# A change to a kernel

A Trainium2 kernel in Tile. Each change is traced through the code before it is run; then its result is given, and at the end why.

## The reference

~~~python
import numpy as np
import jax
import jax.numpy as jnp
def _softmax(x, axis=-1):
    return jax.nn.softmax(x, axis=axis)
def _gelu(x):
    return jax.nn.gelu(x, approximate=True)
def _silu(x):
    return jax.nn.silu(x)
def _sigmoid(x):
    return jax.nn.sigmoid(x)
def _layernorm(x, axis=-1, eps=1e-05):
    m = jnp.mean(x, axis=axis, keepdims=True)
    v = jnp.var(x, axis=axis, keepdims=True)
    return (x - m) / jnp.sqrt(v + eps)
def _scatter_add(tgt, idx, src, axis=0):
    return tgt.at[idx].add(src)
def _segment_sum(src, seg, n):
    return jax.ops.segment_sum(src, seg, n)
kernel_name = 'mk_xattn_ffn_d1_seqx_r4_dacac5'
def setup_inputs(seed: int=0):
    np.random.seed(seed)
    _w = jnp.asarray
    def _rec_inputs():
        import jax
        import jax.numpy as jnp
        _rk = jax.random.key(seed)
        x = 7.22e-05 + 1 * jax.random.normal(jax.random.fold_in(_rk, 1), (16, 128, 512), jnp.float32)
        _lenS = 128 - jax.random.randint(jax.random.fold_in(_rk, 7), (16,), 0, max(1, 128 // 4) + 1, jnp.int32)
        _lenS2 = 128 - jax.random.randint(jax.random.fold_in(_rk, 8), (16,), 0, max(1, 128 // 4) + 1, jnp.int32)
        _ctx_512P = jax.random.normal(jax.random.fold_in(_rk, 11), (16, 16, 128), jnp.float32)
        _ctx_512c = jax.random.dirichlet(jax.random.fold_in(_rk, 511), 0.3 * jnp.ones((16,), jnp.float32), (16, 128))
        _ctx_512t = jnp.einsum('bsk,bkd->bsd', _ctx_512c, _ctx_512P)
        _ctx_512t = _ctx_512t * jax.lax.rsqrt(jnp.mean(jnp.square(_ctx_512t)) + 1e-12) * 0.953939
        ctx_512 = -0.000514642 + 1.00011 * (_ctx_512t + 0.3 * jax.random.normal(jax.random.fold_in(_rk, 611), (16, 128, 128), jnp.float32))
        return (x, ctx_512)
    x, ctx_512 = _rec_inputs()
    def _L0_xattn_setup():
        import jax, jax.numpy as jnp
        import numpy as np
        import math
        NUM_Q_HEADS = 32
        NUM_KV_HEADS = 8
        key = jax.random.key(seed)
        k1, k2, k3 = jax.random.split(key, 3)
        B, S, E = (2, 512, 512)
        kv_E = NUM_KV_HEADS * (E // NUM_Q_HEADS)
        q = jax.random.normal(k1, (B, S, E), dtype=jnp.float32)
        k = jax.random.normal(k2, (B, S, kv_E), dtype=jnp.float32)
        v = jax.random.normal(k3, (B, S, kv_E), dtype=jnp.float32)
        return {'q': q, 'k': k, 'v': v}
    _L0_xattn_all = _L0_xattn_setup()
    _L0_xattn_in = {k: v for k, v in _L0_xattn_all.items() if k in ()}
    del _L0_xattn_all
    def _L0_ffn_setup():
        import jax, jax.numpy as jnp
        import numpy as np
        from jax import lax
        TOP_K = 8
        N_GROUP = 8
        TOPK_GROUP = 4
        SCALING = 2.5
        def _gate(x_flat, gate_weight, e_bias):
            T = x_flat.shape[0]
            E = gate_weight.shape[0]
            logits = x_flat @ gate_weight.T
            scores = jax.nn.sigmoid(logits)
            sfc = scores + e_bias
            grp = sfc.reshape(T, N_GROUP, E // N_GROUP)
            group_scores = lax.top_k(grp, 2)[0].sum(-1)
            _, gidx = lax.top_k(group_scores, TOPK_GROUP)
            rows = jnp.arange(T)[:, None]
            group_mask = jnp.zeros((T, N_GROUP), sfc.dtype).at[rows, gidx].set(1.0)
            score_mask = jnp.repeat(group_mask, E // N_GROUP, axis=1)
            masked = jnp.where(score_mask > 0, sfc, 0.0)
            _, tidx = lax.top_k(masked, TOP_K)
            tw = jnp.take_along_axis(scores, tidx, axis=1)
            tw = tw / (tw.sum(-1, keepdims=True) + 1e-20)
            tw = tw * SCALING
            return (tidx, tw)
        key = jax.random.key(seed)
        ks = jax.random.split(key, 9)
        B, S, D, I, E = (1, 256, 512, 256, 32)
        s = 0.02
        return {'hidden_states': jax.random.normal(ks[0], (B, S, D), jnp.float32), 'gate_weight': jax.random.normal(ks[1], (E, D), jnp.float32) * s, 'e_bias': jnp.zeros((E,), jnp.float32), 'w1': jax.random.normal(ks[2], (E, I, D), jnp.float32) * s, 'w2': jax.random.normal(ks[3], (E, D, I), jnp.float32) * s, 'w3': jax.random.normal(ks[4], (E, I, D), jnp.float32) * s, 'shared_w1': jax.random.normal(ks[5], (I, D), jnp.float32) * s, 'shared_w2': jax.random.normal(ks[6], (D, I), jnp.float32) * s, 'shared_w3': jax.random.normal(ks[7], (I, D), jnp.float32) * s}
    _L0_ffn_all = _L0_ffn_setup()
    _L0_ffn_in = {k: v for k, v in _L0_ffn_all.items() if k in ('gate_weight', 'e_bias', 'w1', 'w2', 'w3', 'shared_w1', 'shared_w2', 'shared_w3')}
    del _L0_ffn_all
    return {'x': x, 'ctx_512': ctx_512, 'L0_ffn_gate_weight': _L0_ffn_in['gate_weight'], 'L0_ffn_e_bias': _L0_ffn_in['e_bias'], 'L0_ffn_w1': _L0_ffn_in['w1'], 'L0_ffn_w2': _L0_ffn_in['w2'], 'L0_ffn_w3': _L0_ffn_in['w3'], 'L0_ffn_shared_w1': _L0_ffn_in['shared_w1'], 'L0_ffn_shared_w2': _L0_ffn_in['shared_w2'], 'L0_ffn_shared_w3': _L0_ffn_in['shared_w3']}
def reference(x, ctx_512, L0_ffn_gate_weight, L0_ffn_e_bias, L0_ffn_w1, L0_ffn_w2, L0_ffn_w3, L0_ffn_shared_w1, L0_ffn_shared_w2, L0_ffn_shared_w3):
    import jax
    import jax.numpy as jnp
    def _L0_xattn_ref(q, k, v):
        import jax, jax.numpy as jnp
        import numpy as np
        import math
        NUM_Q_HEADS = 32
        NUM_KV_HEADS = 8
        B, S, E = q.shape
        H, KV = (NUM_Q_HEADS, NUM_KV_HEADS)
        D = E // H
        G = H // KV
        scale = math.sqrt(D)
        qh = q.reshape(B, S, KV, G, D).transpose(0, 2, 3, 1, 4)
        kh = k.reshape(B, S, KV, D).transpose(0, 2, 1, 3)
        vh = v.reshape(B, S, KV, D).transpose(0, 2, 1, 3)
        scores = jnp.einsum('bkgsd,bktd->bkgst', qh, kh) / scale
        weights = jax.nn.softmax(scores, axis=-1)
        out = jnp.einsum('bkgst,bktd->bkgsd', weights, vh)
        return out.transpose(0, 3, 1, 2, 4).reshape(B, S, E)
    def _L0_ffn_ref(hidden_states, gate_weight, e_bias, w1, w2, w3, shared_w1, shared_w2, shared_w3):
        import jax, jax.numpy as jnp
        import numpy as np
        from jax import lax
        TOP_K = 8
        N_GROUP = 8
        TOPK_GROUP = 4
        SCALING = 2.5
        def _gate(x_flat, gate_weight, e_bias):
            T = x_flat.shape[0]
            E = gate_weight.shape[0]
            logits = x_flat @ gate_weight.T
            scores = jax.nn.sigmoid(logits)
            sfc = scores + e_bias
            grp = sfc.reshape(T, N_GROUP, E // N_GROUP)
            group_scores = lax.top_k(grp, 2)[0].sum(-1)
            _, gidx = lax.top_k(group_scores, TOPK_GROUP)
            rows = jnp.arange(T)[:, None]
            group_mask = jnp.zeros((T, N_GROUP), sfc.dtype).at[rows, gidx].set(1.0)
            score_mask = jnp.repeat(group_mask, E // N_GROUP, axis=1)
            masked = jnp.where(score_mask > 0, sfc, 0.0)
            _, tidx = lax.top_k(masked, TOP_K)
            tw = jnp.take_along_axis(scores, tidx, axis=1)
            tw = tw / (tw.sum(-1, keepdims=True) + 1e-20)
            tw = tw * SCALING
            return (tidx, tw)
        B, S, D = hidden_states.shape
        E = w1.shape[0]
        x = hidden_states.reshape(-1, D)
        T = x.shape[0]
        tidx, tw = _gate(x, gate_weight, e_bias)
        rows = jnp.arange(T)[:, None]
        comb = jnp.zeros((T, E), x.dtype).at[rows, tidx].set(tw)
        g = jnp.einsum('td,eid->tei', x, w1)
        u = jnp.einsum('td,eid->tei', x, w3)
        a = jax.nn.silu(g) * u
        routed = jnp.einsum('tei,edi,te->td', a, w2, comb)
        sh = jax.nn.silu(x @ shared_w1.T) * (x @ shared_w3.T) @ shared_w2.T
        out = routed + sh
        return out.reshape(B, S, D)
    x = x + _L0_xattn_ref(_layernorm(x, axis=-1), ctx_512, ctx_512)
    x = x + _L0_ffn_ref(_layernorm(x, axis=-1), L0_ffn_gate_weight, L0_ffn_e_bias, L0_ffn_w1, L0_ffn_w2, L0_ffn_w3, L0_ffn_shared_w1, L0_ffn_shared_w2, L0_ffn_shared_w3)
    return x
~~~

## The kernel

This version passes the check below.

~~~python
from contextlib import ExitStack
import concourse.bass as bass
import concourse.tile as tile
from concourse import mybir
from concourse.bass import ts
from concourse.masks import make_identity
from concourse._compat import with_exitstack
F32 = mybir.dt.float32
AF = mybir.ActivationFunctionType
ALU = mybir.AluOpType
AX = mybir.AxisListType
PSUM = bass.MemoryType.PSUM
P = 128
EPS = 1e-5
HD = 16
G = 4
NG = 8
TOPK_GROUP = 4
SCALING = 2.5
LOWEST = -3.4e38
@with_exitstack
def tile_xattn_moe(
    ctx: ExitStack,
    tc: tile.TileContext,
    x: bass.AP,
    c: bass.AP,
    cT: bass.AP,
    gwT: bass.AP,
    e_bias: bass.AP,
    w1: bass.AP,
    w3: bass.AP,
    w2: bass.AP,
    sw1: bass.AP,
    sw3: bass.AP,
    sw2: bass.AP,
    out: bass.AP,
):
    nc = tc.nc
    B, S, D = x.shape
    E, _, ND, I = w1.shape
    NI = I // P
    KV = D // HD // G
    NT = B
    NTB = NT // 4
    TB = 512
    GE = E // NG
    const = ctx.enter_context(tc.tile_pool(name="const", bufs=1))
    xpool = ctx.enter_context(tc.tile_pool(name="xp", bufs=1))
    xnp = ctx.enter_context(tc.tile_pool(name="xnp", bufs=3))
    wp = ctx.enter_context(tc.tile_pool(name="wp", bufs=2))
    ps_tr = ctx.enter_context(tc.tile_pool(name="ps_tr", bufs=1, space=PSUM))
    ident = const.tile([P, P], F32, name="ident")
    make_identity(nc, ident)
    xs = [xpool.tile([P, D], F32, tag=f"x{b}", name=f"x{b}") for b in range(B)]
    xnT = [
        xpool.tile([P, ND, TB], F32, tag=f"xnT{k}", name=f"xnT{k}") for k in range(NTB)
    ]
    def layernorm_stats(b, mv):
        st = xnp.tile([P, 6], F32, tag="st", name="st")
        nc.vector.bn_stats(st, xs[b])
        nc.vector.bn_aggr(mv[:, b, :], st)
    def layernorm_rstd(mv, rstd):
        ve = xnp.tile([P, B], F32, tag="ve", name="ve")
        nc.vector.tensor_scalar(ve, mv[:, :, 1], EPS, None, ALU.add)
        sd = xnp.tile([P, B], F32, tag="sd", name="sd")
        nc.scalar.activation(sd, ve, AF.Sqrt)
        r0 = xnp.tile([P, B], F32, tag="r0", name="r0")
        nc.vector.reciprocal(r0, sd)
        h = xnp.tile([P, B], F32, tag="h", name="h")
        nc.vector.tensor_tensor(h, r0, r0, ALU.mult)
        nc.vector.tensor_tensor(h, h, ve, ALU.mult)
        nc.vector.tensor_scalar(h, h, -0.5, 1.5, ALU.mult, ALU.add)
        nc.vector.tensor_tensor(rstd, r0, h, ALU.mult)
    def normalized_T(b, mv, rstd, dst):
        xn = xnp.tile([P, D], F32, tag="xn", name="xn")
        nc.vector.tensor_scalar(
            xn, xs[b], mv[:, b, 0:1], rstd[:, b : b + 1], ALU.subtract, ALU.mult
        )
        tr = ps_tr.tile([P, ND, P], F32, tag="tr", name="tr")
        for k in range(ND):
            nc.tensor.transpose(tr[:, k, :], xn[:, ts(k, P)], ident)
        nc.scalar.copy(dst, tr)
    wtiles = {}
    def load_weights(e):
        a, g, o = (sw1, sw3, sw2) if e < 0 else (w1[e], w3[e], w2[e])
        t1 = wp.tile([P, ND, I], F32, tag="w1", name="w1t")
        nc.sync.dma_start(t1, a)
        t3 = wp.tile([P, ND, I], F32, tag="w3", name="w3t")
        nc.sync.dma_start(t3, g)
        t2 = wp.tile([P, NI, D], F32, tag="w2", name="w2t")
        nc.sync.dma_start(t2, o)
        wtiles[e] = (t1, t3, t2)
    with ExitStack() as ph:
        kpool = ph.enter_context(tc.tile_pool(name="kp", bufs=1))
        ap2 = ph.enter_context(tc.tile_pool(name="ap2", bufs=2))
        ap3 = ph.enter_context(tc.tile_pool(name="ap3", bufs=3))
        ps_sc = ph.enter_context(tc.tile_pool(name="ps_sc", bufs=3, space=PSUM))
        ps_pT = ph.enter_context(tc.tile_pool(name="ps_pT", bufs=2, space=PSUM))
        ps_o = ph.enter_context(tc.tile_pool(name="ps_o", bufs=2, space=PSUM))
        NKB = 3
        kbds = []
        for i in range(NKB):
            kb = kpool.tile([P, ND, 2 * G, P], F32, tag=f"kbd{i}", name=f"kbd{i}")
            (nc.gpsimd if i else nc.vector).memset(kb, 0.0)
            kbds.append(kb)
        cn = kpool.tile([P, B, KV * HD], F32, name="cn")
        def load_keys(b):
            src = cT[b].rearrange("(n k d) t -> d k n t", n=ND, k=2)
            for j in range(2 * G):
                nc.sync.dma_start(
                    kbds[b % NKB][j * HD : (j + 1) * HD, :, j, :], src[:, j // G]
                )
        for b in range(B):
            nc.sync.dma_start(xs[b], x[b])
            if b == 3:
                load_keys(0)
                nc.sync.dma_start(cn[:, 0:4, :], c[0:4].rearrange("b t e -> t b e"))
        for b in range(4, B, 4):
            nc.sync.dma_start(
                cn[:, b : b + 4, :], c[b : b + 4].rearrange("b t e -> t b e")
            )
        mv1 = const.tile([P, B, 2], F32, name="mv1")
        rstd1 = const.tile([P, B], F32, name="rstd1")
        for b in range(B):
            layernorm_stats(b, mv1)
        layernorm_rstd(mv1, rstd1)
        qTs, vas, scs, pTs, os = {}, {}, {}, {}, {}
        def prepare(b):
            if b + 1 < B:
                load_keys(b + 1)
            va = ap3.tile([P, KV, HD + 1], F32, tag="va", name="va")
            nc.gpsimd.memset(va[:, :, HD : HD + 1], 1.0)
            nc.gpsimd.tensor_copy(
                va[:, :, 0:HD], cn[:, b, :].rearrange("p (k d) -> p k d", d=HD)
            )
            qT = ap2.tile([P, ND, P], F32, tag="qT", name="qT")
            normalized_T(b, mv1, rstd1, qT)
            qTs[b], vas[b] = qT, va
        def scores(b, k):
            sc = ps_sc.tile([P, G, P], F32, tag="sc", name="sc")
            nc.tensor.matmul(
                sc,
                lhsT=qTs[b][:, k // 2, :],
                rhs=kbds[b % NKB][:, k // 2, (k % 2) * G : (k % 2 + 1) * G, :],
                start=True,
                stop=True,
            )
            mx = ap3.tile([P, G], F32, tag="mx", name="mx")
            nc.vector.tensor_reduce(mx, sc, AX.X, ALU.max)
            ex = ap3.tile([P, G, P], F32, tag="ex", name="ex")
            nc.vector.tensor_tensor(
                ex, sc, mx.unsqueeze(2).to_broadcast([P, G, P]), ALU.subtract
            )
            nc.scalar.activation(ex, ex, AF.Exp, scale=1.0 / HD**0.5)
            scs[b, k] = ex
        def transposed(b, k):
            ex = scs.pop((b, k))
            pp = ps_pT.tile([P, G, P], F32, tag="pp", name="pp")
            for g in range(G):
                nc.tensor.transpose(pp[:, g, :], ex[:, g, :], ident)
            pT = ap3.tile([P, G, P], F32, tag="pT", name="pT")
            nc.scalar.copy(pT, pp)
            pTs[b, k] = pT
        HK = KV // 2
        def values(b, k):
            pT = pTs.pop((b, k))
            if k % HK == 0:
                os[b] = ps_o.tile([P, HK, G, HD + 1], F32, tag="o", name="o")
            o = os[b]
            for g in range(G):
                nc.tensor.matmul(
                    o[:, k % HK, g, :],
                    lhsT=pT[:, g, :],
                    rhs=vas[b][:, k, :],
                    start=True,
                    stop=True,
                )
            if k % HK == HK - 1:
                of = o.rearrange("p k g e -> p (k g) e")
                ri = ap2.tile([P, HK * G], F32, tag="ri", name="ri")
                nc.vector.reciprocal(ri, of[:, :, HD])
                at = ap2.tile([P, HK * G, HD], F32, tag="at", name="at")
                nc.vector.tensor_tensor(
                    at,
                    of[:, :, 0:HD],
                    ri.unsqueeze(2).to_broadcast([P, HK * G, HD]),
                    ALU.mult,
                )
                half = xs[b][:, ts(k // HK, HK * G * HD)]
                nc.gpsimd.tensor_tensor(
                    half, half, at.rearrange("p h d -> p (h d)"), ALU.add
                )
        items = [(b, k) for b in range(B) for k in range(KV)]
        prepare(0)
        for i in range(len(items) + 3):
            if i < len(items):
                b, k = items[i]
                if k == KV // 2 and b + 1 < B:
                    prepare(b + 1)
                scores(b, k)
            if 0 <= i - 2 < len(items):
                transposed(*items[i - 2])
            if 0 <= i - 3 < len(items):
                values(*items[i - 3])
    gw = const.tile([P, ND, E], F32, name="gw")
    nc.sync.dma_start(gw, gwT)
    eb = const.tile([P, E], F32, name="eb")
    nc.sync.dma_start(eb, e_bias.to_broadcast([P, E]))
    load_weights(-1)
    load_weights(0)
    tri = const.tile([P, NG, NG], F32, name="tri")
    nc.gpsimd.memset(tri, 0.0)
    for i in range(1, NG):
        nc.gpsimd.memset(tri[:, i, 0:i], 1.0)
    ps_gate = ctx.enter_context(tc.tile_pool(name="ps_gate", bufs=1, space=PSUM))
    mv2 = const.tile([P, B, 2], F32, name="mv2")
    rstd2 = const.tile([P, B], F32, name="rstd2")
    for b in range(B):
        layernorm_stats(b, mv2)
    layernorm_rstd(mv2, rstd2)
    lg = ps_gate.tile([P, NT, E], F32, name="lg")
    for b in range(B):
        cols = ts(b % 4, P)
        normalized_T(b, mv2, rstd2, xnT[b // 4][:, :, cols])
        for k in range(ND):
            nc.tensor.matmul(
                lg[:, b, :],
                lhsT=xnT[b // 4][:, k, cols],
                rhs=gw[:, k, :],
                start=(k == 0),
                stop=(k == ND - 1),
            )
    comb = const.tile([P, NT, E], F32, name="comb")
    def route():
        with tc.tile_pool(name="rt", bufs=1) as rt:
            def new(shape, name):
                return rt.tile(shape, F32, tag=name, name=name)
            sg = new([P, NT, E], "sg")
            nc.scalar.activation(sg, lg, AF.Sigmoid)
            sf = new([P, NT, E], "sf")
            nc.vector.tensor_tensor(
                sf, sg, eb.unsqueeze(1).to_broadcast([P, NT, E]), ALU.add
            )
            NQ = NT * NG
            pair = sf.rearrange("p t (q a r) -> p (t q a) r", a=2, r=2)
            hi = new([P, NQ, 2], "hi")
            lo = new([P, NQ, 2], "lo")
            nc.vector.tensor_tensor(
                hi.rearrange("p q a -> p (q a)"), pair[:, :, 0], pair[:, :, 1], ALU.max
            )
            nc.vector.tensor_tensor(
                lo.rearrange("p q a -> p (q a)"), pair[:, :, 0], pair[:, :, 1], ALU.min
            )
            top = new([P, NQ], "top")
            nc.vector.tensor_tensor(top, hi[:, :, 0], hi[:, :, 1], ALU.max)
            s1 = new([P, NQ], "s1")
            nc.vector.tensor_tensor(s1, hi[:, :, 0], hi[:, :, 1], ALU.min)
            s2 = new([P, NQ], "s2")
            nc.vector.tensor_tensor(s2, lo[:, :, 0], lo[:, :, 1], ALU.max)
            nc.vector.tensor_tensor(s1, s1, s2, ALU.max)
            gs = new([P, NT, NG], "gs")
            nc.vector.tensor_tensor(gs.rearrange("p t q -> p (t q)"), top, s1, ALU.add)
            full = [P, NT, NG, NG]
            gj = gs.unsqueeze(2).to_broadcast(full)
            gi = gs.unsqueeze(3).to_broadcast(full)
            gt = new(full, "gt")
            nc.vector.tensor_tensor(gt, gj, gi, ALU.is_gt)
            eq = new(full, "eq")
            nc.vector.tensor_tensor(eq, gj, gi, ALU.is_equal)
            nc.vector.tensor_tensor(
                eq, eq, tri.unsqueeze(1).to_broadcast(full), ALU.mult
            )
            nc.vector.tensor_tensor(gt, gt, eq, ALU.add)
            gm = new([P, NQ], "gm")
            nc.vector.tensor_reduce(
                gm, gt.rearrange("p t i j -> p (t i) j"), AX.X, ALU.add
            )
            nc.vector.tensor_scalar(gm, gm, TOPK_GROUP - 0.5, None, ALU.is_lt)
            ms = new([P, NT, E], "ms")
            nc.vector.tensor_tensor(
                ms.rearrange("p t (q r) -> p (t q) r", r=GE),
                sf.rearrange("p t (q r) -> p (t q) r", r=GE),
                gm.unsqueeze(2).to_broadcast([P, NQ, GE]),
                ALU.mult,
            )
            nc.vector.tensor_scalar(ms, ms, 0.0, None, ALU.add)
            t8 = new([P, NT, 8], "t8")
            rp = new([P, NT, E], "rp")
            for t in range(NT):
                nc.vector.max(t8[:, t, :], ms[:, t, :])
                nc.vector.match_replace(rp[:, t, :], t8[:, t, :], ms[:, t, :], LOWEST)
            nc.vector.tensor_tensor(rp, rp, ms, ALU.is_lt)
            nc.vector.tensor_tensor(rp, rp, sg, ALU.mult)
            sm = new([P, NT], "sm")
            nc.vector.tensor_reduce(sm, rp, AX.X, ALU.add)
            nc.vector.tensor_scalar(sm, sm, 1e-20, None, ALU.add)
            nc.vector.reciprocal(sm, sm)
            nc.vector.tensor_tensor(
                comb, rp, sm.unsqueeze(2).to_broadcast([P, NT, E]), ALU.mult
            )
            nc.vector.tensor_scalar(comb, comb, SCALING, None, ALU.mult)
    fp = ctx.enter_context(tc.tile_pool(name="fp", bufs=3))
    ps_g = ctx.enter_context(tc.tile_pool(name="ps_g", bufs=2, space=PSUM))
    ps_u = ctx.enter_context(tc.tile_pool(name="ps_u", bufs=2, space=PSUM))
    ps_y = ctx.enter_context(tc.tile_pool(name="ps_y", bufs=2, space=PSUM))
    acts = {}
    def up(e, k):
        t1, t3, _ = wtiles[e]
        a = fp.tile([P, NI, TB], F32, tag="a", name="a")
        for i in range(NI):
            g = ps_g.tile([P, TB], F32, tag="g", name="g")
            u = ps_u.tile([P, TB], F32, tag="u", name="u")
            for w, acc in ((t1, g), (t3, u)):
                for d in range(ND):
                    nc.tensor.matmul(
                        acc,
                        lhsT=w[:, d, ts(i, P)],
                        rhs=xnT[k][:, d, :],
                        start=(d == 0),
                        stop=(d == ND - 1),
                    )
            sl = fp.tile([P, TB], F32, tag="sl", name="sl")
            nc.scalar.activation(sl, g, AF.Silu)
            nc.vector.tensor_tensor(a[:, i, :], sl, u, ALU.mult)
        acts[e, k] = a
    def down(e, k):
        a = acts.pop((e, k))
        t2 = wtiles[e][2]
        for j in range(4):
            b = 4 * k + j
            y = ps_y.tile([P, D], F32, tag="y", name="y")
            for i in range(NI):
                nc.tensor.matmul(
                    y,
                    lhsT=a[:, i, ts(j, P)],
                    rhs=t2[:, i, :],
                    start=(i == 0),
                    stop=(i == NI - 1),
                )
            if e < 0:
                nc.vector.tensor_tensor(xs[b], y, xs[b], ALU.add)
            else:
                nc.vector.scalar_tensor_tensor(
                    xs[b], y, comb[:, b, e : e + 1], xs[b], ALU.mult, ALU.add
                )
            if e == E - 1:
                nc.sync.dma_start(out[b], xs[b])
    steps = [(e, k) for e in range(-1, E) for k in range(NTB)]
    for n in range(len(steps) + 1):
        if n < len(steps):
            e, k = steps[n]
            up(e, k)
        if n == 0:
            route()
        if n > 0:
            e, k = steps[n - 1]
            down(e, k)
            if k == NTB - 1 and e + 2 < E:
                load_weights(e + 2)
def kernel(
    x,
    ctx_512,
    L0_ffn_gate_weight,
    L0_ffn_e_bias,
    L0_ffn_w1,
    L0_ffn_w2,
    L0_ffn_w3,
    L0_ffn_shared_w1,
    L0_ffn_shared_w2,
    L0_ffn_shared_w3,
):
    import numpy as np
    import concourse.bacc as bacc
    from concourse.bass_utils import run_bass_kernel_spmd
    def rows_inner(w):
        w = np.asarray(w)
        *lead, rows, k = w.shape
        w = w.reshape(*lead, rows, k // P, P)
        n = len(lead)
        return np.ascontiguousarray(w.transpose(*range(n), n + 2, n + 1, n))
    c = np.ascontiguousarray(ctx_512)
    ins = {
        "x": np.ascontiguousarray(x),
        "c": c,
        "cT": np.ascontiguousarray(c.transpose(0, 2, 1)),
        "gwT": rows_inner(L0_ffn_gate_weight),
        "e_bias": np.ascontiguousarray(L0_ffn_e_bias).reshape(1, -1),
        "w1": rows_inner(L0_ffn_w1),
        "w3": rows_inner(L0_ffn_w3),
        "w2": rows_inner(L0_ffn_w2),
        "sw1": rows_inner(L0_ffn_shared_w1),
        "sw3": rows_inner(L0_ffn_shared_w3),
        "sw2": rows_inner(L0_ffn_shared_w2),
    }
    nc = bacc.Bacc("TRN2", target_bir_lowering=False, num_devices=1)
    arrays, args = {}, []
    for name, a in ins.items():
        arrays[f"in_{name}_dram"] = a
        args.append(
            nc.dram_tensor(
                f"in_{name}_dram", a.shape, mybir.dt.from_np(a.dtype), kind="ExternalInput"
            ).ap()
        )
    args.append(
        nc.dram_tensor("out_0_dram", ins["x"].shape, F32, kind="ExternalOutput").ap()
    )
    with tile.TileContext(nc) as tc:
        tile_xattn_moe(tc, *args)
    r = run_bass_kernel_spmd(nc, [arrays], core_ids=[0])
    return r.results[0]["out_0_dram"]
~~~

## The check

Each version is built for the chip and then run in the instruction-level simulator with its race detector on. The run must end, and the outputs must be finite and agree with the reference within bounds. A version can fail by a data race, a semaphore race, a deadlock, NaN or inf, wrong values, a read of memory that it has not written, or a refusal by the build. The simulator fills memory that was never written with NaN and refuses most reads of bytes that still belong to an earlier tile. Tile gives a tile its slot at its first write; tiles of one tag take their slots in the order in which the code first writes them, while other ready work may be reordered; a deadlock over slots is found when the kernel is built.

## Change 1, to the kernel above

~~~diff
--- before.py
+++ after.py
@@ -1,4 +1,4 @@
-from contextlib import ExitStack
+from contextlib import ExitStack, nullcontext
 import concourse.bass as bass
 import concourse.tile as tile
 from concourse import mybir
@@ -6,10 +6,13 @@
 from concourse.masks import make_identity
 from concourse._compat import with_exitstack
 F32 = mybir.dt.float32
+F16 = mybir.dt.float16
+I32 = mybir.dt.int32
 AF = mybir.ActivationFunctionType
 ALU = mybir.AluOpType
 AX = mybir.AxisListType
 PSUM = bass.MemoryType.PSUM
+DRAM = bass.MemoryType.DRAM
 P = 128
 EPS = 1e-5
 HD = 16
@@ -18,6 +21,8 @@
 TOPK_GROUP = 4
 SCALING = 2.5
 LOWEST = -3.4e38
+TOPK = 8
+NW = 3
 @with_exitstack
 def tile_xattn_moe(
     ctx: ExitStack,
@@ -44,10 +49,11 @@
     NTB = NT // 4
     TB = 512
     GE = E // NG
+    NQT = 160
     const = ctx.enter_context(tc.tile_pool(name="const", bufs=1))
     xpool = ctx.enter_context(tc.tile_pool(name="xp", bufs=1))
     xnp = ctx.enter_context(tc.tile_pool(name="xnp", bufs=3))
-    wp = ctx.enter_context(tc.tile_pool(name="wp", bufs=2))
+    dram = ctx.enter_context(tc.tile_pool(name="dram", bufs=1, space=DRAM))
     ps_tr = ctx.enter_context(tc.tile_pool(name="ps_tr", bufs=1, space=PSUM))
     ident = const.tile([P, P], F32, name="ident")
     make_identity(nc, ident)
@@ -80,16 +86,7 @@
         for k in range(ND):
             nc.tensor.transpose(tr[:, k, :], xn[:, ts(k, P)], ident)
         nc.scalar.copy(dst, tr)
-    wtiles = {}
-    def load_weights(e):
-        a, g, o = (sw1, sw3, sw2) if e < 0 else (w1[e], w3[e], w2[e])
-        t1 = wp.tile([P, ND, I], F32, tag="w1", name="w1t")
-        nc.sync.dma_start(t1, a)
-        t3 = wp.tile([P, ND, I], F32, tag="w3", name="w3t")
-        nc.sync.dma_start(t3, g)
-        t2 = wp.tile([P, NI, D], F32, tag="w2", name="w2t")
-        nc.sync.dma_start(t2, o)
-        wtiles[e] = (t1, t3, t2)
+        return xn
     with ExitStack() as ph:
         kpool = ph.enter_context(tc.tile_pool(name="kp", bufs=1))
         ap2 = ph.enter_context(tc.tile_pool(name="ap2", bufs=2))
@@ -206,22 +203,81 @@
     nc.sync.dma_start(gw, gwT)
     eb = const.tile([P, E], F32, name="eb")
     nc.sync.dma_start(eb, e_bias.to_broadcast([P, E]))
-    load_weights(-1)
-    load_weights(0)
     tri = const.tile([P, NG, NG], F32, name="tri")
     nc.gpsimd.memset(tri, 0.0)
     for i in range(1, NG):
         nc.gpsimd.memset(tri[:, i, 0:i], 1.0)
-    ps_gate = ctx.enter_context(tc.tile_pool(name="ps_gate", bufs=1, space=PSUM))
+    wp = ctx.enter_context(tc.tile_pool(name="wp", bufs=1))
+    wup = [wp.tile([P, 2, ND, I], F32, name=f"wup{r}") for r in range(NW)]
+    wdn = [wp.tile([P, NI, D], F32, name=f"wdn{r}") for r in range(NW)]
+    sup = wp.tile([P, 2, ND, I], F32, name="sup")
+    sdn = wp.tile([P, NI, D], F32, name="sdn")
+    nc.sync.dma_start(sup[:, 0], sw1)
+    nc.sync.dma_start(sup[:, 1], sw3)
+    nc.sync.dma_start(sdn, sw2)
+    rows = dram.tile([NT * P, D + E], F32, name="rows")
+    ps_gu = ctx.enter_context(tc.tile_pool(name="ps_gu", bufs=2, space=PSUM))
+    ps_y = ctx.enter_context(tc.tile_pool(name="ps_y", bufs=2, space=PSUM))
+    early = ctx.enter_context(ExitStack())
+    ps_rt = early.enter_context(tc.tile_pool(name="ps_rt", bufs=1, space=PSUM))
+    rc = ctx.enter_context(tc.tile_pool(name="rc", bufs=1))
+    ints = early.enter_context(tc.tile_pool(name="ints", bufs=2))
+    def iota(shape, pattern, base, mult, dtype, name):
+        i = ints.tile(shape, I32, tag="i", name="i")
+        nc.gpsimd.iota(i, pattern, base=base, channel_multiplier=mult)
+        f = rc.tile(shape, dtype, name=name)
+        nc.gpsimd.tensor_copy(f, i)
+        return f
+    slot_r = iota([P, P], [[1, P]], 0, 0, F16, "slot_r")
+    tile_q = iota([P, NQT], [[1, NQT]], 0, 0, F16, "tile_q")
+    expert = iota([P, E], [[1, E]], 0, 0, F32, "expert")
+    expert_p = iota([E, P], [[0, P]], 0, 1, F16, "expert_p")
+    token1 = iota([P, NT], [[P, NT]], 1, 1, F32, "token1")
+    slot_r1 = iota([P, P], [[1, P]], 1, 0, F16, "slot_r1")
+    ident16 = rc.tile([P, P], F16, name="ident16")
+    nc.gpsimd.tensor_copy(ident16, ident)
+    token_e = rc.tile([P, 2, E, E], F16, name="token_e")
+    for b in range(2):
+        nc.gpsimd.iota(
+            token_ei := ints.tile([P, E, E], I32, tag="i", name="i"),
+            [[0, E], [0, E]],
+            base=1 + b * P,
+            channel_multiplier=1,
+        )
+        nc.gpsimd.tensor_copy(token_e[:, b], token_ei)
+        nc.gpsimd.affine_select(
+            token_e[:, b],
+            token_e[:, b],
+            [[1, E], [-1, E]],
+            ALU.is_equal,
+            0.0,
+            base=0,
+            channel_multiplier=0,
+        )
+    ones = rc.tile([P, P], F16, name="ones")
+    nc.gpsimd.memset(ones, 1.0)
+    before = rc.tile([P, P], F16, name="before")
+    nc.gpsimd.memset(before, 0.0)
+    nc.gpsimd.affine_select(
+        before, before, [[-1, P]], ALU.is_ge, 1.0, base=0, channel_multiplier=1
+    )
+    upto = rc.tile([P, P], F16, name="upto")
+    nc.gpsimd.memset(upto, 0.0)
+    nc.gpsimd.affine_select(
+        upto, upto, [[-1, P]], ALU.is_gt, 1.0, base=0, channel_multiplier=1
+    )
+    before_tile = rc.tile([E, E], F16, name="before_tile")
+    nc.gpsimd.tensor_scalar(before_tile, before[0:E, 0:E], float(P), None, ALU.mult)
     mv2 = const.tile([P, B, 2], F32, name="mv2")
     rstd2 = const.tile([P, B], F32, name="rstd2")
     for b in range(B):
         layernorm_stats(b, mv2)
     layernorm_rstd(mv2, rstd2)
-    lg = ps_gate.tile([P, NT, E], F32, name="lg")
+    lg = ps_rt.tile([P, NT, E], F32, tag="rank", name="lg")
     for b in range(B):
         cols = ts(b % 4, P)
-        normalized_T(b, mv2, rstd2, xnT[b // 4][:, :, cols])
+        xn = normalized_T(b, mv2, rstd2, xnT[b // 4][:, :, cols])
+        nc.sync.dma_start(rows[ts(b, P), 0:D], xn)
         for k in range(ND):
             nc.tensor.matmul(
                 lg[:, b, :],
@@ -230,102 +286,259 @@
                 start=(k == 0),
                 stop=(k == ND - 1),
             )
-    comb = const.tile([P, NT, E], F32, name="comb")
+    token = const.tile([P, NQT], I32, name="token")
+    owner = const.tile([P, NQT], F32, name="owner")
+    load_e = const.tile([P, 2, NQT], I32, name="load_e")
     def route():
-        with tc.tile_pool(name="rt", bufs=1) as rt:
-            def new(shape, name):
-                return rt.tile(shape, F32, tag=name, name=name)
-            sg = new([P, NT, E], "sg")
-            nc.scalar.activation(sg, lg, AF.Sigmoid)
-            sf = new([P, NT, E], "sf")
-            nc.vector.tensor_tensor(
-                sf, sg, eb.unsqueeze(1).to_broadcast([P, NT, E]), ALU.add
-            )
-            NQ = NT * NG
-            pair = sf.rearrange("p t (q a r) -> p (t q a) r", a=2, r=2)
-            hi = new([P, NQ, 2], "hi")
-            lo = new([P, NQ, 2], "lo")
-            nc.vector.tensor_tensor(
-                hi.rearrange("p q a -> p (q a)"), pair[:, :, 0], pair[:, :, 1], ALU.max
-            )
-            nc.vector.tensor_tensor(
-                lo.rearrange("p q a -> p (q a)"), pair[:, :, 0], pair[:, :, 1], ALU.min
-            )
-            top = new([P, NQ], "top")
-            nc.vector.tensor_tensor(top, hi[:, :, 0], hi[:, :, 1], ALU.max)
-            s1 = new([P, NQ], "s1")
-            nc.vector.tensor_tensor(s1, hi[:, :, 0], hi[:, :, 1], ALU.min)
-            s2 = new([P, NQ], "s2")
-            nc.vector.tensor_tensor(s2, lo[:, :, 0], lo[:, :, 1], ALU.max)
-            nc.vector.tensor_tensor(s1, s1, s2, ALU.max)
-            gs = new([P, NT, NG], "gs")
-            nc.vector.tensor_tensor(gs.rearrange("p t q -> p (t q)"), top, s1, ALU.add)
-            full = [P, NT, NG, NG]
-            gj = gs.unsqueeze(2).to_broadcast(full)
-            gi = gs.unsqueeze(3).to_broadcast(full)
-            gt = new(full, "gt")
-            nc.vector.tensor_tensor(gt, gj, gi, ALU.is_gt)
-            eq = new(full, "eq")
-            nc.vector.tensor_tensor(eq, gj, gi, ALU.is_equal)
-            nc.vector.tensor_tensor(
-                eq, eq, tri.unsqueeze(1).to_broadcast(full), ALU.mult
-            )
-            nc.vector.tensor_tensor(gt, gt, eq, ALU.add)
-            gm = new([P, NQ], "gm")
-            nc.vector.tensor_reduce(
-                gm, gt.rearrange("p t i j -> p (t i) j"), AX.X, ALU.add
-            )
-            nc.vector.tensor_scalar(gm, gm, TOPK_GROUP - 0.5, None, ALU.is_lt)
-            ms = new([P, NT, E], "ms")
-            nc.vector.tensor_tensor(
-                ms.rearrange("p t (q r) -> p (t q) r", r=GE),
-                sf.rearrange("p t (q r) -> p (t q) r", r=GE),
-                gm.unsqueeze(2).to_broadcast([P, NQ, GE]),
-                ALU.mult,
-            )
-            nc.vector.tensor_scalar(ms, ms, 0.0, None, ALU.add)
-            t8 = new([P, NT, 8], "t8")
-            rp = new([P, NT, E], "rp")
-            for t in range(NT):
-                nc.vector.max(t8[:, t, :], ms[:, t, :])
-                nc.vector.match_replace(rp[:, t, :], t8[:, t, :], ms[:, t, :], LOWEST)
-            nc.vector.tensor_tensor(rp, rp, ms, ALU.is_lt)
-            nc.vector.tensor_tensor(rp, rp, sg, ALU.mult)
-            sm = new([P, NT], "sm")
-            nc.vector.tensor_reduce(sm, rp, AX.X, ALU.add)
-            nc.vector.tensor_scalar(sm, sm, 1e-20, None, ALU.add)
-            nc.vector.reciprocal(sm, sm)
-            nc.vector.tensor_tensor(
-                comb, rp, sm.unsqueeze(2).to_broadcast([P, NT, E]), ALU.mult
-            )
-            nc.vector.tensor_scalar(comb, comb, SCALING, None, ALU.mult)
-    fp = ctx.enter_context(tc.tile_pool(name="fp", bufs=3))
-    ps_g = ctx.enter_context(tc.tile_pool(name="ps_g", bufs=2, space=PSUM))
-    ps_u = ctx.enter_context(tc.tile_pool(name="ps_u", bufs=2, space=PSUM))
-    ps_y = ctx.enter_context(tc.tile_pool(name="ps_y", bufs=2, space=PSUM))
+        rt = early.enter_context(tc.tile_pool(name="rt", bufs=1))
+        oh = early.enter_context(tc.tile_pool(name="oh", bufs=3))
+        def new(shape, name, dtype=F32):
+            return rt.tile(shape, dtype, tag=name, name=name)
+        sg = new([P, NT, E], "sg")
+        nc.scalar.activation(sg, lg, AF.Sigmoid)
+        sf = new([P, NT, E], "sf")
+        nc.vector.tensor_tensor(
+            sf, sg, eb.unsqueeze(1).to_broadcast([P, NT, E]), ALU.add
+        )
+        NQ = NT * NG
+        pair = sf.rearrange("p t (q a r) -> p (t q a) r", a=2, r=2)
+        hi = new([P, NQ, 2], "hi")
+        lo = new([P, NQ, 2], "lo")
+        nc.vector.tensor_tensor(
+            hi.rearrange("p q a -> p (q a)"), pair[:, :, 0], pair[:, :, 1], ALU.max
+        )
+        nc.vector.tensor_tensor(
+            lo.rearrange("p q a -> p (q a)"), pair[:, :, 0], pair[:, :, 1], ALU.min
+        )
+        top = new([P, NQ], "top")
+        nc.vector.tensor_tensor(top, hi[:, :, 0], hi[:, :, 1], ALU.max)
+        s1 = new([P, NQ], "s1")
+        nc.vector.tensor_tensor(s1, hi[:, :, 0], hi[:, :, 1], ALU.min)
+        s2 = new([P, NQ], "s2")
+        nc.vector.tensor_tensor(s2, lo[:, :, 0], lo[:, :, 1], ALU.max)
+        nc.vector.tensor_tensor(s1, s1, s2, ALU.max)
+        gs = new([P, NT, NG], "gs")
+        nc.vector.tensor_tensor(gs.rearrange("p t q -> p (t q)"), top, s1, ALU.add)
+        full = [P, NT, NG, NG]
+        gj = gs.unsqueeze(2).to_broadcast(full)
+        gi = gs.unsqueeze(3).to_broadcast(full)
+        gt = new(full, "gt")
+        nc.vector.tensor_tensor(gt, gj, gi, ALU.is_gt)
+        eq = new(full, "eq")
+        nc.vector.tensor_tensor(eq, gj, gi, ALU.is_equal)
+        nc.vector.tensor_tensor(
+            eq, eq, tri.unsqueeze(1).to_broadcast(full), ALU.mult
+        )
+        nc.vector.tensor_tensor(gt, gt, eq, ALU.add)
+        gm = new([P, NQ], "gm")
+        nc.vector.tensor_reduce(
+            gm, gt.rearrange("p t i j -> p (t i) j"), AX.X, ALU.add
+        )
+        nc.vector.tensor_scalar(gm, gm, TOPK_GROUP - 0.5, None, ALU.is_lt)
+        ms = new([P, NT, E], "ms")
+        nc.vector.tensor_tensor(
+            ms.rearrange("p t (q r) -> p (t q) r", r=GE),
+            sf.rearrange("p t (q r) -> p (t q) r", r=GE),
+            gm.unsqueeze(2).to_broadcast([P, NQ, GE]),
+            ALU.mult,
+        )
+        nc.vector.tensor_scalar(ms, ms, 0.0, None, ALU.add)
+        t8 = new([P, NT, 8], "t8")
+        rp = new([P, NT, E], "rp")
+        for t in range(NT):
+            nc.vector.max(t8[:, t, :], ms[:, t, :])
+            nc.vector.match_replace(rp[:, t, :], t8[:, t, :], ms[:, t, :], LOWEST)
+        comb = new([P, NT, E], "comb")
+        nc.vector.tensor_tensor(comb, rp, ms, ALU.is_lt)
+        nc.vector.tensor_tensor(comb, comb, sg, ALU.mult)
+        sm = new([P, NT], "sm")
+        nc.vector.tensor_reduce(sm, comb, AX.X, ALU.add)
+        nc.vector.tensor_scalar(sm, sm, 1e-20, None, ALU.add)
+        nc.vector.reciprocal(sm, sm)
+        nc.vector.tensor_tensor(
+            comb, comb, sm.unsqueeze(2).to_broadcast([P, NT, E]), ALU.mult
+        )
+        nc.vector.tensor_scalar(comb, comb, SCALING, None, ALU.mult)
+        nc.sync.dma_start(rows.rearrange("(t p) d -> p t d", p=P)[:, :, D:], comb)
+        sel = new([P, NT, E], "sel", F16)
+        nc.vector.tensor_tensor(sel, rp, ms, ALU.is_lt)
+        small = ps_rt.tile([P, 512], F32, tag="small", name="count")
+        count = small[0:E, 0:1]
+        for b in range(NT):
+            nc.tensor.matmul(
+                count,
+                lhsT=sel[:, b, :],
+                rhs=ones[:, 0:1],
+                start=(b == 0),
+                stop=(b == NT - 1),
+            )
+        ni = new([E, 1], "ni", I32)
+        nc.vector.tensor_scalar(ni, count, float(P - 1), None, ALU.add)
+        nc.vector.tensor_scalar(ni, ni, 7, None, ALU.arith_shift_right)
+        tiles = new([E, 1], "tiles", F16)
+        nc.vector.tensor_copy(tiles, ni)
+        rank = ps_rt.tile([P, NT, E], F32, tag="rank", name="rank")
+        nc.tensor.matmul(rank, lhsT=before, rhs=sel, start=True, stop=False)
+        for b in range(NT - 1):
+            nc.tensor.matmul(
+                rank[:, b + 1 :, :],
+                lhsT=ones,
+                rhs=sel[:, b : b + 1, :].to_broadcast([P, NT - 1 - b, E]),
+                start=False,
+                stop=False,
+            )
+        nc.tensor.matmul(
+            rank,
+            lhsT=tiles.to_broadcast([E, P]),
+            rhs=before_tile.unsqueeze(1).to_broadcast([E, NT, E]),
+            start=False,
+            stop=True,
+        )
+        key = new([P, NT, E], "key")
+        nc.vector.scalar_tensor_tensor(key, rank, 1.0, sel, ALU.add, ALU.mult)
+        small = ps_rt.tile([P, 512], F32, tag="small", name="ends")
+        end_p = small[0:E, 0:1]
+        nc.tensor.matmul(end_p, lhsT=upto[0:E, 0:E], rhs=tiles, start=True, stop=True)
+        end = new([E, 1], "end")
+        nc.vector.tensor_copy(end, end_p)
+        begin = new([E, 1], "begin")
+        nc.vector.tensor_tensor(begin, end, tiles, ALU.subtract)
+        past = new([E, NQT], "past", F16)
+        nc.vector.tensor_scalar(past, tile_q[0:E, :], end, None, ALU.is_ge)
+        mine = new([E, NQT], "mine", F16)
+        nc.vector.scalar_tensor_tensor(
+            mine, tile_q[0:E, :], begin, past, ALU.is_ge, ALU.subtract
+        )
+        small = ps_rt.tile([P, 512], F32, tag="small", name="owners")
+        owner_p = small[:, 0:NQT]
+        nc.tensor.matmul(owner_p, lhsT=expert_p, rhs=mine, start=True, stop=True)
+        nc.vector.tensor_copy(owner, owner_p)
+        nc.vector.tensor_copy(load_e[:, 0, :], owner)
+        nc.gpsimd.memset(load_e[:, 1, 0:NW], 1)
+        nc.vector.tensor_tensor(
+            load_e[:, 1, NW:], owner[:, NW:], owner[:, : NQT - NW], ALU.not_equal
+        )
+        count16 = new([E, 1], "count16", F16)
+        nc.vector.tensor_copy(count16, count)
+        small = ps_rt.tile([P, 512], F32, tag="small", name="lasts")
+        nc.tensor.matmul(
+            small[:, 0:E],
+            lhsT=count16.to_broadcast([E, P]),
+            rhs=ident16[0:E, 0:E],
+            start=True,
+            stop=False,
+        )
+        nc.tensor.matmul(
+            small[:, 0:E],
+            lhsT=tiles.to_broadcast([E, P]),
+            rhs=before_tile,
+            start=False,
+            stop=True,
+        )
+        last_slot = new([P, E], "last_slot")
+        nc.vector.tensor_copy(last_slot, small[:, 0:E])
+        pad = new([P, 2, E], "pad")
+        for b in range(2):
+            nc.vector.scalar_tensor_tensor(
+                pad[:, b, :],
+                last_slot,
+                token1[:, b : b + 1],
+                rank[:, b, :],
+                ALU.add,
+                ALU.subtract,
+            )
+        nc.vector.scalar_tensor_tensor(
+            pad, sel[:, 0:2, :], 4096.0, pad, ALU.mult, ALU.add
+        )
+        padT = ps_rt.tile([E, P], F32, tag="tok", name="padT")
+        for b in range(2):
+            for e in range(E):
+                hp = oh.tile([P, P], F16, tag="hp", name="hp")
+                nc.vector.tensor_scalar(
+                    hp, slot_r1, pad[:, b, e : e + 1], None, ALU.is_equal
+                )
+                nc.tensor.matmul(
+                    padT,
+                    lhsT=token_e[:, b, e, :],
+                    rhs=hp,
+                    start=(b == 0 and e == 0),
+                    stop=(b == 1 and e == E - 1),
+                )
+        pad16 = new([E, P], "pad16", F16)
+        nc.vector.tensor_tensor(pad16, padT, slot_r1[0:E, :], ALU.subtract)
+        single = new([E, 1], "single")
+        nc.vector.tensor_scalar(single, tiles, 1.0, None, ALU.is_equal)
+        mine1 = new([E, NQT], "mine1", F16)
+        nc.vector.tensor_scalar(mine1, mine, single, None, ALU.mult)
+        small = ps_rt.tile([P, 512], F32, tag="small", name="fills")
+        nc.tensor.matmul(small[:, 0:NQT], lhsT=pad16, rhs=mine1, start=True, stop=True)
+        fill = new([P, NQT], "fill")
+        nc.vector.tensor_scalar(fill, small[:, 0:NQT], token1[:, 0:1], None, ALU.add)
+        slots = new([P, NT, TOPK], "slots")
+        for b in range(NT):
+            nc.vector.max(slots[:, b, :], key[:, b, :])
+        si = new([P, NT, TOPK], "si", I32)
+        nc.vector.tensor_scalar(si, slots, -1.0, None, ALU.add)
+        qi = new([P, NT, TOPK], "qi", I32)
+        nc.vector.tensor_scalar(qi, si, 7, None, ALU.arith_shift_right)
+        nc.vector.tensor_scalar(si, si, P - 1, None, ALU.bitwise_and)
+        sq = new([P, NT, TOPK], "sq")
+        nc.vector.tensor_copy(sq, qi)
+        sr = new([P, NT, TOPK], "sr")
+        nc.vector.tensor_copy(sr, si)
+        tok = ps_rt.tile([P, NQT], F32, tag="tok", name="tok")
+        for b in range(NT):
+            hr = oh.tile([P, TOPK, P], F16, tag="hr", name="hr")
+            hq = oh.tile([P, TOPK, NQT], F16, tag="hq", name="hq")
+            for k in range(TOPK):
+                nc.vector.tensor_scalar(
+                    hr[:, k, :],
+                    slot_r,
+                    sr[:, b, k : k + 1],
+                    token1[:, b : b + 1],
+                    ALU.is_equal,
+                    ALU.mult,
+                )
+                nc.vector.tensor_scalar(
+                    hq[:, k, :], tile_q, sq[:, b, k : k + 1], None, ALU.is_equal
+                )
+                nc.tensor.matmul(
+                    tok,
+                    lhsT=hr[:, k, :],
+                    rhs=hq[:, k, :],
+                    start=(b == 0 and k == 0),
+                    stop=(b == NT - 1 and k == TOPK - 1),
+                )
+        empty = new([P, NQT], "empty")
+        nc.vector.tensor_scalar(empty, tok, 0.5, None, ALU.is_lt)
+        nc.vector.tensor_tensor(fill, fill, empty, ALU.mult)
+        nc.vector.tensor_tensor(fill, fill, tok, ALU.add)
+        nc.vector.tensor_scalar(token, fill, -1.0, 0.0, ALU.add, ALU.max)
+        nc.vector.scalar_tensor_tensor(
+            owner, empty, 1000.0, owner, ALU.mult, ALU.add
+        )
+    fp = early.enter_context(tc.tile_pool(name="fp", bufs=2))
     acts = {}
-    def up(e, k):
-        t1, t3, _ = wtiles[e]
-        a = fp.tile([P, NI, TB], F32, tag="a", name="a")
+    def shared_up(k):
+        a = fp.tile([P, NI, TB], F32, tag="sa", name="sa")
         for i in range(NI):
-            g = ps_g.tile([P, TB], F32, tag="g", name="g")
-            u = ps_u.tile([P, TB], F32, tag="u", name="u")
-            for w, acc in ((t1, g), (t3, u)):
+            g = ps_gu.tile([P, TB], F32, tag="gu", name="g")
+            u = ps_gu.tile([P, TB], F32, tag="gu", name="u")
+            for w, acc in ((0, g), (1, u)):
                 for d in range(ND):
                     nc.tensor.matmul(
                         acc,
-                        lhsT=w[:, d, ts(i, P)],
+                        lhsT=sup[:, w, d, ts(i, P)],
                         rhs=xnT[k][:, d, :],
                         start=(d == 0),
                         stop=(d == ND - 1),
                     )
-            sl = fp.tile([P, TB], F32, tag="sl", name="sl")
+            sl = fp.tile([P, TB], F32, tag="ssl", name="ssl")
             nc.scalar.activation(sl, g, AF.Silu)
             nc.vector.tensor_tensor(a[:, i, :], sl, u, ALU.mult)
-        acts[e, k] = a
-    def down(e, k):
-        a = acts.pop((e, k))
-        t2 = wtiles[e][2]
+        acts[k] = a
+    def shared_down(k):
+        a = acts.pop(k)
         for j in range(4):
             b = 4 * k + j
             y = ps_y.tile([P, D], F32, tag="y", name="y")
@@ -333,30 +546,122 @@
                 nc.tensor.matmul(
                     y,
                     lhsT=a[:, i, ts(j, P)],
-                    rhs=t2[:, i, :],
+                    rhs=sdn[:, i, :],
                     start=(i == 0),
                     stop=(i == NI - 1),
                 )
-            if e < 0:
-                nc.vector.tensor_tensor(xs[b], y, xs[b], ALU.add)
-            else:
-                nc.vector.scalar_tensor_tensor(
-                    xs[b], y, comb[:, b, e : e + 1], xs[b], ALU.mult, ALU.add
-                )
-            if e == E - 1:
-                nc.sync.dma_start(out[b], xs[b])
-    steps = [(e, k) for e in range(-1, E) for k in range(NTB)]
-    for n in range(len(steps) + 1):
-        if n < len(steps):
-            e, k = steps[n]
-            up(e, k)
-        if n == 0:
-            route()
-        if n > 0:
-            e, k = steps[n - 1]
-            down(e, k)
-            if k == NTB - 1 and e + 2 < E:
-                load_weights(e + 2)
+            nc.vector.tensor_tensor(xs[b], y, xs[b], ALU.add)
+            nc.sync.dma_start(out[b], xs[b])
+    route()
+    for k in range(NTB + 1):
+        if k < NTB:
+            shared_up(k)
+        if k > 0:
+            shared_down(k - 1)
+    early.close()
+    NTILES = (NT * P * TOPK + E * (P - 1)) // P
+    tp = ctx.enter_context(tc.tile_pool(name="tp", bufs=3))
+    ps_a = ctx.enter_context(tc.tile_pool(name="ps_a", bufs=1, space=PSUM))
+    ps_x = ctx.enter_context(tc.tile_pool(name="ps_x", bufs=2, space=PSUM))
+    flat = out.rearrange("b s d -> (b s) d")
+    xg, xT, al, last = {}, {}, {}, []
+    def fetch(q):
+        r = q % NW
+        with tc.issue_after(last[0]) if last else nullcontext():
+            _, (e, new_e) = nc.values_load_multi_w_load_instructions(
+                load_e[0:1, :, q],
+                engines=[mybir.EngineType.SP],
+                min_val=0,
+                max_val=E - 1,
+                skip_runtime_bounds_check_because="experts' numbers and flags",
+                bass_reorder=False,
+            )
+        for dst, src in ((wup[r][:, 0], w1), (wup[r][:, 1], w3), (wdn[r], w2)):
+            dma = nc.sync.dma_start(
+                dst,
+                src[bass.ds(e, 1)].rearrange("o p a b -> (o p) a b"),
+                cond=new_e,
+                bounds_check="skip_entire_dma",
+            )
+        last[:] = [dma.ins]
+        t = tp.tile([P, D + E], F32, tag="xg", name="xg")
+        nc.gpsimd.indirect_dma_start(
+            out=t,
+            out_offset=None,
+            in_=rows[:, :],
+            in_offset=bass.IndirectOffsetOnAxis(ap=token[:, q : q + 1], axis=0),
+        )
+        xg[q] = t
+    def turn(q):
+        tr = ps_x.tile([P, ND, P], F32, tag="trx", name="trx")
+        for k in range(ND):
+            nc.tensor.transpose(tr[:, k, :], xg[q][:, ts(k, P)], ident)
+        t = tp.tile([P, ND, P], F32, tag="xT", name="xT")
+        nc.scalar.copy(t, tr)
+        xT[q] = t
+    def up(q):
+        gu = ps_gu.tile([P, 2, I], F32, tag="gu", name="gu")
+        for d in range(ND):
+            nc.tensor.matmul(
+                gu,
+                lhsT=xT[q][:, d, :],
+                rhs=wup[q % NW][:, :, d, :],
+                start=(d == 0),
+                stop=(d == ND - 1),
+            )
+        del xT[q]
+        sl = tp.tile([P, I], F32, tag="sl", name="sl")
+        nc.scalar.activation(sl, gu[:, 0, :], AF.Silu)
+        a = tp.tile([P, I], F32, tag="a", name="a")
+        nc.vector.tensor_tensor(a, sl, gu[:, 1, :], ALU.mult)
+        own = tp.tile([P, E], F32, tag="own", name="own")
+        wt = tp.tile([P, 1], F32, tag="wt", name="wt")
+        nc.vector.scalar_tensor_tensor(
+            own,
+            expert,
+            owner[:, q : q + 1],
+            xg.pop(q)[:, D:],
+            ALU.is_equal,
+            ALU.mult,
+            accum_out=wt,
+        )
+        al[q] = a, wt
+    def down(q):
+        a, wt = al.pop(q)
+        at = ps_a.tile([P, NI, P], F32, tag="at", name="at")
+        for i in range(NI):
+            nc.tensor.transpose(at[:, i, :], a[:, ts(i, P)], ident)
+        aT = tp.tile([P, NI, P], F32, tag="aT", name="aT")
+        nc.vector.tensor_copy(aT, at)
+        y = ps_y.tile([P, D], F32, tag="y", name="y")
+        for i in range(NI):
+            nc.tensor.matmul(
+                y,
+                lhsT=aT[:, i, :],
+                rhs=wdn[q % NW][:, i, :],
+                start=(i == 0),
+                stop=(i == NI - 1),
+            )
+        yw = tp.tile([P, D], F32, tag="yw", name="yw")
+        nc.scalar.activation(yw, y, AF.Copy, scale=wt)
+        nc.gpsimd.indirect_dma_start(
+            out=flat,
+            out_offset=bass.IndirectOffsetOnAxis(ap=token[:, q : q + 1], axis=0),
+            in_=yw,
+            in_offset=None,
+            compute_op=ALU.add,
+            bounds_check=NT * P - 1,
+            oob_is_err=True,
+        )
+    for n in range(-2, NTILES + 1):
+        if n + 2 < NTILES:
+            fetch(n + 2)
+        if 0 <= n + 1 < NTILES:
+            turn(n + 1)
+        if 0 <= n < NTILES:
+            up(n)
+        if n - 1 >= 0:
+            down(n - 1)
 def kernel(
     x,
     ctx_512,
~~~

### Trace

1. Hunks in order.
- Imports and constants: F16, I32, DRAM, `TOPK = 8`, `NW = 3`, `NQT = 160`.
- Pools: the double-buffered `wp` goes; a DRAM pool `dram` arrives. `normalized_T` now returns `xn`; `load_weights` goes.
- After attention: `wup[0..2]`, `wdn[0..2]`, `sup`, `sdn`, DRAM tile `rows`, PSUM pools `ps_gu`, `ps_y`, `ps_rt`, and integer tables in `rc`.
- Layernorm 2 stores each `xn` to `rows`; `lg` moves to tag "rank".
- `route` grows slot ranks, `owner`, `load_e` and `token`, through PSUM tags "rank", "small", "tok".
- The dense expert loop becomes `shared_up`/`shared_down`, which store `out`, then a per-tile pipeline `fetch`, `turn`, `up`, `down` with a gather and a scatter-add.

2. PSUM banks. Before `early.close()`: `ps_tr` 1, `ps_gu` 2, `ps_y` 2, `ps_rt` 3 (rank is 16*32 fp32 = 2 KiB; small is 512 fp32; tok is 160 fp32). That is 8. After it: 1 + 2 + 2 + `ps_a` 1 + `ps_x` 2 = 8. The eight banks of the Trainium skill's PSUM page hold both phases.

3. SBUF, roughly per partition at the widest point: x and xnT 64 KiB, weights 48, `xnp` 7, const 5, `rc` 7, `ints` 8, `rt` about 30, `oh` 14, `fp` 12. That is under 200 KiB against about 208 usable. `rc` opens before `ints`, `rt`, `oh` and `fp`, so the close of `early` leaves it in place below them.

4. Does tag "small" (bufs=1) deadlock? `nc.vector.tensor_copy(count16, count)` comes after "ends" and "owners" in the code, yet reads the first tile. The release of `count` needs that copy; the copy needs only the count matmuls and the fresh `count16`. It depends on nothing from "ends", so it can be scheduled ahead of it. No cycle follows from the dependencies.

5. Ranks. `before[p,j]` is 1 for p < j, so the first matmul counts earlier tokens of the block; the `ones` matmuls add earlier blocks; `before_tile` adds 128 times the tiles of earlier experts. The first write is `start=True` over the whole bank and the rest accumulate. `key` is rank + 1 where selected; eight maxima recover the slots. The largest values, 20352 in fp32 and token numbers up to 2048 in fp16, are exact. `tok` receives exactly one contribution per occupied slot.

6. Duplicate indices in a scatter. The Trainium skill's DMA page says that a repeated destination in one accumulating DMA loses additions. Single-tile expert: `pad` = count + 1 + unselected tokens before t, so the unselected tokens of the first 256 fill slots count..127 in order; selected ones are lifted by 4096. Multi-tile expert: empty slots take token p < 128, while real tokens of its last tile have rank at least 128 and therefore index at least 128. Tiles beyond the end take tokens 0..127. All unique. Empty slots get `owner` + 1000, so `wt` is 0.

7. Tile count: (16384 + 4064) // 128 = 159, within 160 columns. `owner` is the expert number inside [begin, end) and 0 past it. `load_e[:, 1, 0:NW]` is 1, so the first three fetches always load and no ring entry is read unwritten. From q = 3 the flag is `owner[q] != owner[q-3]`, and a skipped load leaves the right expert in the slot. `load_e` is formed before the 1000 is added, so its indices stay in 0..31.

8. Operands. Gather width is D + E = 544, equal to a `rows` row. `gu` is [P, 2, 256] = 512 fp32, one bank, and `rhs=wup[...][:, :, d, :]` has the same 512 columns. `scalar_tensor_tensor` calls with PSUM input take only one such tensor. GpSimd touches no PSUM in the added lines. The Trainium skill requires casts and accumulation in a DMA to be issued from GpSimd, and the scatter-add is. How the builder treats `cond=new_e` is not printed.

9. The weight ring, by hand. `r = q % NW`, and the loop body is `fetch(n + 2)`, `turn(n + 1)`, `up(n)`, `down(n - 1)`.
- n = -2: fetch(0) into slot 0. n = -1: fetch(1) into slot 1, turn(0).
- n = 0: fetch(2) into slot 2, turn(1), up(0) reads `wup[0]`: correct.
- n = 1: fetch(3) into slot 0, turn(2), up(1) reads `wup[1]`: correct; down(0) reads `wdn[0]`.
Is `wdn[0]` still tile 0's? `fetch(3)` was traced before `down(0)`, and `(wdn[r], w2)` is among its three loads.

10. In general n + 2 and n - 1 differ by 3, so they share a slot on every trip. `wup` is safe: `up(n)` reads slot n % 3 while fetch(n+2) writes another. `wdn` is not: its read is one trip later than `up`. These are fixed tiles, not new tiles per fetch, so the dependency tracker sees a write in `fetch(n+2)` followed by a read in `down(n-1)` and orders the read after the write. The order is enforced, so there is no race; the data is that of tile n+2.

11. When does it matter? With 16384 assignments over 32 experts, an expert averages 512 tokens, about four or five tiles. If an expert owns tiles 0..4, then owner[3] = owner[0] skips the load and down(0) is right; owner[5] differs from owner[2], so down(2) uses the next expert's `w2`. So up to the last three tiles of each expert take the wrong down matrix: more than half of the real tiles. Middle trip n = 80: fetch(82) and down(79) both use slot 1. Last trips: n = 157 has no fetch(159), so the final tiles are untouched by this, but they are few.

12. Size. Gate and up values have deviation about 0.02 * sqrt(512) = 0.45; the product is about 0.1; after `w2` about 0.035, and eight experts with weights near 0.31 give about 0.03 per output element. Replacing `w2` by an independent matrix in over half the tiles leaves an error of the same size, a few hundredths on outputs near 1. It is finite and far above fp32 rounding; the bound itself is not printed.

13. The `out` store precedes the scatter-adds in code, and `flat` views the same tensor; whether external DRAM is tracked is not printed, so nothing is claimed there.

14. Ranking: the `wdn` slot overwritten one trip early is certain on every schedule. It raises no fault on the way, since every byte read is written and ordered. The forecast is finite wrong values; the remaining doubt is a bound loose enough to absorb the few-percent error.

Verdict before the run: it gives wrong values (chance of passing: 12 in 100).

### Result

The version gave wrong values.

~~~text
output 0 (16, 128, 512): relative error 2.638e-02 (under 2e-2 is asked for); farthest at (11, 91, 263): -0.15847769379615784 for 0.0532476007938385
~~~

## Trying a fix

Steps 9 to 11 found it: `fetch(n + 2)` refills `wdn[r]` before `down(n - 1)` reads it. Step 12's small finite error fits output 0's 2.638e-02 against 2e-2, including -0.158 for 0.053 at (11, 91, 263). Moving `down` first needs no fourth slot; `wup` is already safe.

~~~diff
--- before.py
+++ after.py
@@ -655,4 +655,6 @@
         )
     for n in range(-2, NTILES + 1):
+        if n - 1 >= 0:
+            down(n - 1)
         if n + 2 < NTILES:
             fetch(n + 2)
@@ -661,6 +663,4 @@
         if 0 <= n < NTILES:
             up(n)
-        if n - 1 >= 0:
-            down(n - 1)
 def kernel(
     x,
~~~

`down(n - 1)` now reads slot (n - 1) % 3 before `fetch(n + 2)` may refill it, and the load waits for that read. The flag's distance of three stays right, and `al[n - 1]` exists from the trip before. The final trip still runs `down(158)`. No tile or bank is added; at most three `xg` tiles are live. The remaining risk is a second numeric fault in the routing, hidden by the first. Chance of passing: 91 in 100.

The patched version passed the check.

The pass confirms that the refill before `down` was the fault behind the wrong values; the patched version was not run on a chip. The patch cures it: the load into `wdn[r]` now waits for the last read of tile n - 1's matrix. The fetch distance, three slots and skipped loads stay.

## Why change 1 failed

The rule is program order: on a fixed tile, a read traced after a write is ordered after it and gets its data, and a ring does not rename the tile. Before the change each `load_weights` call made new tiles from `wp`, and `load_weights(e + 2)` stood after the last `down` of expert e. A chip would be harmed too: the code's own order, enforced by dependencies, supplies the wrong matrix.

The trace in hindsight. The forecast was right. Steps 9 and 10 decided it, with the general distance of three; step 11 rightly traced how `new_e` hides part of it. Recounted: 20448 // 128 = 159 tiles, 82 and 79 both in slot 1, eight banks in each phase, 544 floats per row.

Step 12's size, a few hundredths, agrees with the result; its bound was not printed and proves to be 2e-2. The routed share of the error was not run separately. Step 8 left the handling of `cond=new_e` open and step 13 the ordering of the `out` stores against the scatter-adds. The patched version changes only the place of `down` in the loop, so both were accepted by build and simulator.

To carry over. When weights move to a ring of fixed buffers filled ahead, take each reader separately and compare its trip distance from the fill with the ring length; where they are equal, the fill must stand after that read in the code; where the distance is greater, the ring is too short whatever the order within a trip.
